# Two-layer transformer: int8 and ternary MLPs, masked cross-attention, routed experts

A Trainium2 kernel in Tile, and a series of changes to it. Each change is traced through the code, then its result is given.

The kernel keeps four residual tiles `X[b]` in the `const` pool. Layer 0, with pools `w0` and `l0` open, runs a smooth-quantised int8 gated block per batch and then a ternary-weight MLP; layer 1, with `l1` open after those two close, runs cross-attention over four groups of four heads and then eight experts with top-2 routing. TensorE does matmuls and transposes into the PSUM tags `acc` and `tp` (four slots each), ScalarE and VectorE evacuate PSUM, GpSimd does SBUF-only elementwise work, and DMA loads weights into shared tags. Tile generates all semaphores from the tile accesses, and a slot passes to the next tile of its tag once every accessor of the old one is done. The page "SBUF — State Buffer" of the Trainium skill gives 224 KiB per partition less 16 KiB of descriptor scratch, so about 208 KiB, of which `const` takes 49.97 and `small` 9.5.

## The inputs

The reference program's inputs, by name, type and shape:

~~~text
x: float32 [4, 512, 512]
fside_BxS2xS2_0: float32 [4, 512, 512]
ctx_1024: float32 [4, 512, 256]
mask_BxS2_bf1: bool [4, 512]
g_xattn: float32 [2]
g_ffn: float32 [2]
L0_ffn_w_fc: float32 [1280, 512]
L0_ffn_w_proj: float32 [512, 1280]
L1_xattn_Wq: float32 [512, 2048]
L1_xattn_Wk: float32 [256, 1024]
L1_xattn_Wv: float32 [256, 1024]
L1_xattn_Wo: float32 [2048, 512]
L1_ffn_router_w: float32 [8, 512]
L1_ffn_norm_w: float32 [512]
L1_ffn_gate_w: float32 [8, 512, 256]
L1_ffn_up_w: float32 [8, 512, 256]
L1_ffn_down_w: float32 [8, 256, 512]
~~~

## The kernel

This version passes the check below.

~~~python
import math
from contextlib import ExitStack
import concourse.bass as bass
import concourse.tile as tile
from concourse import mybir
from concourse.masks import make_identity
from concourse._compat import with_exitstack
F32 = mybir.dt.float32
BF16 = mybir.dt.bfloat16
AF = mybir.ActivationFunctionType
ALU = mybir.AluOpType
AX = mybir.AxisListType
P = 128
B, S, D = 4, 512, 512
NT = S // P
KD = D // P
LN_EPS = 1e-5
Q_EPS = 1e-6
QMAX = 127.0
ROUND = 12582912.0
INNER = 256
HF = 1280
NH = HF // P
NHEAD, NKV, HD = 16, 8, 128
DC = 256
KC = DC // P
HG = 4
NG = NHEAD // HG
KVG = NKV // NG
MASKED = -1.0e30
NE, TOPK, FE = 8, 2, 256
NF = FE // P
RMS_EPS = 1e-6
MOE_SCALE = NE / TOPK
@with_exitstack
def kernel_body(
    ctx: ExitStack,
    tc: tile.TileContext,
    x: bass.AP,
    fside: bass.AP,
    cvec: bass.AP,
    mask: bass.AP,
    g_xattn: bass.AP,
    g_ffn: bass.AP,
    w_fc: bass.AP,
    w_proj: bass.AP,
    wq: bass.AP,
    wk: bass.AP,
    wv: bass.AP,
    wo: bass.AP,
    router_w: bass.AP,
    norm_w: bass.AP,
    gate_w: bass.AP,
    up_w: bass.AP,
    down_w: bass.AP,
    out: bass.AP,
):
    nc = tc.nc
    cp = ctx.enter_context(tc.tile_pool(name="const", bufs=1))
    sm = ctx.enter_context(tc.tile_pool(name="small", bufs=4))
    acc_p = ctx.enter_context(tc.tile_pool(name="acc", bufs=4, space=bass.MemoryType.PSUM))
    tp_p = ctx.enter_context(tc.tile_pool(name="tp", bufs=4, space=bass.MemoryType.PSUM))
    ident = cp.tile([P, P], F32, name="ident")
    make_identity(nc, ident)
    ones = cp.tile([P, P], F32, name="ones")
    nc.gpsimd.memset(ones, 1.0)
    X = []
    for b in range(B):
        X.append(cp.tile([P, NT, D], F32, name=f"x{b}"))
    ctxT = [cp.tile([P, KC, S], F32, name=f"ctxT{b}") for b in range(B)]
    def rows(t):
        return t.rearrange("(t p) k -> p t k", p=P)
    nc.sync.dma_start(X[0], rows(x[0]))
    gates = cp.tile([P, 4], F32, name="gates")
    nc.sync.dma_start(gates[:, 0:2], g_xattn.partition_broadcast(P))
    nc.sync.dma_start(gates[:, 2:4], g_ffn.partition_broadcast(P))
    tg = cp.tile([P, 4], F32, name="tg")
    nc.scalar.activation(tg, gates, AF.Tanh)
    tg_xa0, tg_xa1, tg_ff0, tg_ff1 = (tg[:, i : i + 1] for i in range(4))
    turn = [0]
    def evacuate(dst, src):
        turn[0] ^= 1
        if turn[0]:
            nc.scalar.copy(dst, src)
        else:
            nc.vector.tensor_copy(dst, src)
    def acc_tile():
        return acc_p.tile([P, 512], F32, tag="acc", name="acc")
    def tp_tile():
        return tp_p.tile([P, 512], F32, tag="tp", name="tp")
    def small(n, tag):
        return sm.tile([P, n], F32, tag=tag, name=tag)
    def sqrt_of(v, n, tag):
        y0 = small(n, tag + "_y0")
        nc.scalar.activation(y0, v, AF.Sqrt)
        r = small(n, tag + "_r")
        nc.vector.reciprocal(r, y0)
        d = small(n, tag + "_d")
        nc.vector.tensor_tensor(d, v, r, ALU.mult)
        nc.vector.tensor_tensor(d, d, y0, ALU.subtract)
        y = small(n, tag + "_y")
        nc.vector.scalar_tensor_tensor(y, d, 0.5, y0, ALU.mult, ALU.add)
        return y
    def layer_norm(b, dst):
        mv = sm.tile([P, NT, 2], F32, tag="ln_mv", name="ln_mv")
        for t in range(NT):
            st = small(6, "ln_st")
            nc.vector.bn_stats(st, X[b][:, t, :])
            nc.vector.bn_aggr(mv[:, t, :], st)
        ve = small(NT, "ln_ve")
        nc.vector.tensor_scalar_add(ve, mv[:, :, 1], LN_EPS)
        sd = sqrt_of(ve, NT, "ln")
        rstd = small(NT, "ln_rstd")
        nc.vector.reciprocal(rstd, sd)
        for t in range(NT):
            nc.vector.tensor_scalar(
                dst[:, t, :], X[b][:, t, :], mv[:, t, 0:1], rstd[:, t : t + 1], ALU.subtract, ALU.mult
            )
    def transposed(src, k):
        tp = tp_tile()
        for t in range(NT):
            nc.tensor.transpose(tp[:, t * P : (t + 1) * P], src[:, t, k * P : (k + 1) * P], ident)
        return tp
    def row_of(cols, n, pool):
        dg = pool.tile([P, 512], F32, tag="dg", name="dg")
        for i in range(n):
            nc.gpsimd.tensor_scalar(dg[:, i * P : (i + 1) * P], ident, cols[:, i : i + 1], None, ALU.mult)
        ps = tp_tile()
        nc.tensor.matmul(ps[:, : n * P], lhsT=ones, rhs=dg[:, : n * P], start=True, stop=True)
        return ps
    with tc.tile_pool(name="w0", bufs=1) as w0, tc.tile_pool(name="l0", bufs=2) as l0:
        def quantize(src, kt, scale_row, dst, tag):
            k = kt * P
            for t in range(NT):
                nc.vector.tensor_tensor(src[:, t, :], src[:, t, :], scale_row[:, :k], ALU.mult)
            mx = small(NT, tag + "_mx")
            nc.vector.tensor_reduce(mx, src, AX.X, ALU.max, apply_absolute_value=True)
            sc = small(NT, tag + "_sc")
            nc.vector.tensor_scalar(sc, mx, Q_EPS, 1.0 / QMAX, ALU.max, ALU.mult)
            rs = small(NT, tag + "_rs")
            nc.vector.reciprocal(rs, sc)
            for t in range(NT):
                nc.vector.tensor_scalar(src[:, t, :], src[:, t, :], rs[:, t : t + 1], QMAX, ALU.mult, ALU.min)
            nc.vector.tensor_scalar(src, src, -QMAX, ROUND, ALU.max, ALU.add)
            for i in range(kt):
                tp = transposed(src, i)
                nc.scalar.activation(dst[:, i, :], tp, AF.Copy, bias=-ROUND)
            return sc
        def smooth_quant(a, w, kt, tag):
            am = small(2 * kt, tag + "_am")
            for i in range(kt):
                nc.vector.tensor_reduce(
                    am[:, i : i + 1], transposed(a, i), AX.X, ALU.max, apply_absolute_value=True
                )
                nc.vector.tensor_reduce(
                    am[:, kt + i : kt + i + 1], transposed(w, i), AX.X, ALU.max, apply_absolute_value=True
                )
            nc.vector.tensor_scalar_max(am, am, Q_EPS)
            q = small(kt, tag + "_q")
            nc.vector.reciprocal(q, am[:, kt:])
            nc.vector.tensor_tensor(q, am[:, :kt], q, ALU.mult)
            s = sqrt_of(q, kt, tag + "_s")
            nc.vector.tensor_scalar_max(s, s, Q_EPS)
            rs = small(kt, tag + "_rs")
            nc.vector.reciprocal(rs, s)
            rs_row = row_of(rs, kt, l0)
            s_row = row_of(s, kt, l0)
            aT = l0.tile([P, kt, S], BF16, tag=f"q{kt}", name="aT", bufs=3)
            wT = l0.tile([P, kt, S], BF16, tag=f"q{kt}", name="wT", bufs=3)
            a_sc = quantize(a, kt, rs_row, aT, tag + "a")
            w_sc = quantize(w, kt, s_row, wT, tag + "w")
            w_row = l0.tile([P, 512], F32, tag="w_row", name="w_row")
            nc.scalar.copy(w_row, row_of(w_sc, NT, l0))
            return aT, wT, a_sc, w_row
        def load_int8_weights(b):
            fs = l0.tile([P, NT, D], F32, tag="b8", name=f"fs{b}", bufs=5)
            nc.sync.dma_start(fs, rows(fside[b]))
            cr = l0.tile([P, NT, DC], F32, tag="cr", name=f"cr{b}")
            nc.sync.dma_start(cr, rows(cvec[b]))
            return fs, cr
        def int8_block(b, fs, cr):
            xn = l0.tile([P, NT, D], F32, tag="b8", name=f"xq{b}", bufs=5)
            layer_norm(b, xn)
            for i in range(KC):
                evacuate(ctxT[b][:, i, :], transposed(cr, i))
            aT, wT, a_sc, w_row = smooth_quant(xn, fs, KD, "up")
            act = l0.tile([P, NT, INNER], F32, tag="act", name="act", bufs=1)
            for t in range(NT):
                ps = acc_tile()
                for i in range(KD):
                    nc.tensor.matmul(
                        ps, lhsT=aT[:, i, t * P : (t + 1) * P], rhs=wT[:, i, :], start=(i == 0), stop=(i == KD - 1)
                    )
                h = l0.tile([P, 512], F32, tag="h", name="h")
                nc.vector.scalar_tensor_tensor(h, ps, a_sc[:, t : t + 1], w_row, ALU.mult, ALU.mult)
                nc.scalar.activation(act[:, t, :], h[:, :INNER], AF.Silu)
                nc.gpsimd.tensor_tensor(act[:, t, :], act[:, t, :], h[:, INNER:], ALU.mult)
            aT, wT, a_sc, w_row = smooth_quant(act, cr, INNER // P, "dn")
            gsc = small(NT, "gsc")
            nc.vector.tensor_scalar(gsc, a_sc, tg_xa0, None, ALU.mult)
            for t in range(NT):
                ps = acc_tile()
                for i in range(INNER // P):
                    nc.tensor.matmul(
                        ps,
                        lhsT=aT[:, i, t * P : (t + 1) * P],
                        rhs=wT[:, i, :],
                        start=(i == 0),
                        stop=(i == INNER // P - 1),
                    )
                y = l0.tile([P, 512], F32, tag="h", name="y")
                nc.vector.scalar_tensor_tensor(y, ps, gsc[:, t : t + 1], w_row, ALU.mult, ALU.mult)
                nc.gpsimd.tensor_tensor(X[b][:, t, :], X[b][:, t, :], y, ALU.add)
        fcT = w0.tile([P, KD, HF], F32, name="fcT")
        pjT = w0.tile([P, NH, D], F32, name="pjT")
        def load_transposed(src, dst, n_rows, n_cols):
            step = min(4, n_cols)
            for r in range(n_rows):
                st = l0.tile([P, HF], F32, tag="b8", name="stage", bufs=5)
                nc.scalar.dma_start(st[:, : n_cols * P], src[r * P : (r + 1) * P, :])
                for c0 in range(0, n_cols, step):
                    n = min(step, n_cols - c0)
                    tp = tp_tile()
                    for c in range(n):
                        nc.tensor.transpose(
                            tp[:, c * P : (c + 1) * P], st[:, (c0 + c) * P : (c0 + c + 1) * P], ident
                        )
                    evacuate(
                        dst[:, c0 : c0 + n, r * P : (r + 1) * P],
                        tp[:, : n * P].rearrange("p (c k) -> p c k", k=P),
                    )
        def ternarize(w, n, k, tag):
            part = small(n + 1, tag + "_part")
            nc.vector.tensor_reduce(part[:, :n], w, AX.X, ALU.add, apply_absolute_value=True)
            nc.vector.tensor_reduce(part[:, n:], part[:, :n], AX.X, ALU.add)
            ps = acc_tile()
            nc.tensor.matmul(ps[:, 0:1], lhsT=ones, rhs=part[:, n:], start=True, stop=True)
            mean = small(1, tag + "_mean")
            nc.vector.tensor_scalar(mean, ps[:, 0:1], 1.0 / (HF * D), 1e-5, ALU.mult, ALU.max)
            thr = small(2, tag + "_thr")
            nc.vector.tensor_scalar(thr[:, 0:1], mean, 0.7, None, ALU.mult)
            nc.vector.tensor_scalar(thr[:, 1:2], mean, -0.7, None, ALU.mult)
            for i in range(n):
                lo = l0.tile([P, HF], F32, tag="b8", name="lo", bufs=5)
                nc.vector.tensor_scalar(lo[:, :k], w[:, i, :], thr[:, 1:2], mean, ALU.is_lt, ALU.mult)
                nc.vector.tensor_scalar(w[:, i, :], w[:, i, :], thr[:, 0:1], mean, ALU.is_gt, ALU.mult)
                nc.gpsimd.tensor_tensor(w[:, i, :], w[:, i, :], lo[:, :k], ALU.subtract)
        def ternary_block(b):
            xn = l0.tile([P, NT, D], F32, tag="b8", name=f"xf{b}", bufs=5)
            layer_norm(b, xn)
            xT = l0.tile([P, KD, S], F32, tag="b8", name=f"xfT{b}", bufs=5)
            for i in range(KD):
                evacuate(xT[:, i, :], transposed(xn, i))
            hs = []
            for j in range(NH):
                ps = acc_tile()
                for i in range(KD):
                    nc.tensor.matmul(
                        ps, lhsT=fcT[:, i, j * P : (j + 1) * P], rhs=xT[:, i, :], start=(i == 0), stop=(i == KD - 1)
                    )
                h = l0.tile([P, S], F32, tag="hT", name="hT", bufs=10)
                nc.scalar.activation(h, ps, AF.Relu)
                nc.gpsimd.tensor_tensor(h, h, h, ALU.mult)
                hs.append(h)
            for t in range(NT):
                ps = acc_tile()
                for j in range(NH):
                    nc.tensor.matmul(
                        ps, lhsT=hs[j][:, t * P : (t + 1) * P], rhs=pjT[:, j, :], start=(j == 0), stop=(j == NH - 1)
                    )
                nc.vector.scalar_tensor_tensor(X[b][:, t, :], ps, tg_ff0, X[b][:, t, :], ALU.mult, ALU.add)
        int8_block(0, *load_int8_weights(0))
        load_transposed(w_fc, fcT, NH, KD)
        load_transposed(w_proj, pjT, KD, NH)
        ternarize(fcT, KD, HF, "fc")
        ternarize(pjT, NH, D, "pj")
        for b in range(1, B):
            nc.sync.dma_start(X[b], rows(x[b]))
            int8_block(b, *load_int8_weights(b))
            ternary_block(b - 1)
        ternary_block(B - 1)
    l1 = ctx.enter_context(tc.tile_pool(name="l1", bufs=2))
    def normed(b):
        xn = l1.tile([P, NT, D], F32, tag="xn", name=f"xn{b}", bufs=1)
        layer_norm(b, xn)
        xT = l1.tile([P, KD, S], F32, tag=f"xT{b}", name=f"xT{b}", bufs=1)
        for i in range(KD):
            evacuate(xT[:, i, :], transposed(xn, i))
        return xn, xT
    mask_u8 = l1.tile([P, B * S], mybir.dt.uint8, name="mask_u8", bufs=1)
    nc.sync.dma_start(mask_u8, mask.rearrange("b s -> (b s)").partition_broadcast(P))
    mask_b = l1.tile([P, B, S], BF16, name="mask_b", bufs=1)
    nc.vector.tensor_scalar(
        mask_b.rearrange("p b s -> p (b s)"), mask_u8, -MASKED, MASKED, ALU.mult, ALU.add
    )
    seen = cp.tile([P, B], F32, name="seen")
    nc.vector.tensor_reduce(seen, mask_u8.rearrange("p (b s) -> p b s", b=B), AX.X, ALU.max)
    def load_group(g):
        c0 = g * HG * HD
        k0 = g * KVG * HD
        tq = l1.tile([P, KD, HG * HD], F32, tag="w8", name=f"wq{g}", bufs=4)
        nc.sync.dma_start(tq, wq[:, c0 : c0 + HG * HD].rearrange("(k p) n -> p k n", p=P))
        tkv = l1.tile([P, 2, KC, KVG * HD], F32, tag="w4", name=f"wkv{g}", bufs=2)
        nc.sync.dma_start(tkv[:, 0], wk[:, k0 : k0 + KVG * HD].rearrange("(k p) n -> p k n", p=P))
        nc.sync.dma_start(tkv[:, 1], wv[:, k0 : k0 + KVG * HD].rearrange("(k p) n -> p k n", p=P))
        to = l1.tile([P, HG, D], F32, tag="w8", name=f"wo{g}", bufs=4)
        nc.sync.dma_start(to, wo[c0 : c0 + HG * HD, :].rearrange("(h p) n -> p h n", p=P))
        return tq, tkv, to
    def keys_values(b, tkv):
        kT = l1.tile([P, KVG, S], F32, tag="kT", name="kT")
        for j in range(KVG):
            ps = acc_tile()
            for i in range(KC):
                nc.tensor.matmul(
                    ps,
                    lhsT=tkv[:, 0, i, j * HD : (j + 1) * HD],
                    rhs=ctxT[b][:, i, :],
                    start=(i == 0),
                    stop=(i == KC - 1),
                )
            evacuate(kT[:, j, :], ps)
        v = l1.tile([P, NT, KVG * HD], F32, tag="v", name="v")
        for t in range(NT):
            ps = acc_tile()
            for i in range(KC):
                nc.tensor.matmul(
                    ps[:, : KVG * HD],
                    lhsT=ctxT[b][:, i, t * P : (t + 1) * P],
                    rhs=tkv[:, 1, i, :],
                    start=(i == 0),
                    stop=(i == KC - 1),
                )
            evacuate(v[:, t, :], ps[:, : KVG * HD])
        return kT, v
    def attention_weights(b, xT, tq, kT, h):
        ps = acc_tile()
        for i in range(KD):
            nc.tensor.matmul(
                ps, lhsT=tq[:, i, h * HD : (h + 1) * HD], rhs=xT[:, i, :], start=(i == 0), stop=(i == KD - 1)
            )
        qT = l1.tile([P, S], F32, tag="qT", name="qT")
        nc.scalar.mul(qT, ps, 1.0 / math.sqrt(HD))
        nmax = small(NT, "nmax")
        total = small(NT, "total")
        es = []
        for t in range(NT):
            ps = acc_tile()
            nc.tensor.matmul(
                ps, lhsT=qT[:, t * P : (t + 1) * P], rhs=kT[:, h * KVG // HG, :], start=True, stop=True
            )
            e = l1.tile([P, S], F32, tag="e", name="e", bufs=8)
            nc.vector.tensor_tensor_reduce(
                e, ps, mask_b[:, b, :], -1.0, 3.0e38, ALU.add, ALU.min, nmax[:, t : t + 1]
            )
            nc.scalar.activation(
                e, e, AF.Exp, bias=nmax[:, t : t + 1], scale=-1.0, accum_out=total[:, t : t + 1]
            )
            es.append(e)
        rt = small(NT, "rt")
        nc.vector.reciprocal(rt, total)
        nc.vector.tensor_scalar(rt, rt, seen[:, b : b + 1], None, ALU.mult)
        for t in range(NT):
            nc.gpsimd.tensor_scalar(es[t], es[t], rt[:, t : t + 1], None, ALU.mult)
        return es
    def attend(es, v, h):
        eT = []
        for s in range(NT):
            tp = tp_tile()
            for t in range(NT):
                nc.tensor.transpose(tp[:, t * P : (t + 1) * P], es[t][:, s * P : (s + 1) * P], ident)
            et = l1.tile([P, S], F32, tag="eT", name="eT", bufs=5)
            evacuate(et, tp)
            eT.append(et)
        ps = acc_tile()
        j = h * KVG // HG
        for s in range(NT):
            nc.tensor.matmul(
                ps, lhsT=v[:, s, j * HD : (j + 1) * HD], rhs=eT[s], start=(s == 0), stop=(s == NT - 1)
            )
        oT = l1.tile([P, S], F32, tag="oT", name="oT", bufs=8)
        evacuate(oT, ps)
        return oT
    def project(b, oTs, to):
        for t in range(NT):
            ps = acc_tile()
            for h in range(HG):
                nc.tensor.matmul(
                    ps, lhsT=oTs[h][:, t * P : (t + 1) * P], rhs=to[:, h, :], start=(h == 0), stop=(h == HG - 1)
                )
            nc.vector.scalar_tensor_tensor(X[b][:, t, :], ps, tg_xa1, X[b][:, t, :], ALU.mult, ALU.add)
    groups = {0: load_group(0)}
    xTs = [normed(b)[1] for b in range(B)]
    pending = None
    oTs = []
    def finish(p):
        es, v, h, b, to = p
        oTs.append(attend(es, v, h))
        if h == HG - 1:
            project(b, oTs, to)
            oTs.clear()
    for g in range(NG):
        tq, tkv, to = groups.pop(g)
        if g + 1 < NG:
            groups[g + 1] = load_group(g + 1)
        for b in range(B):
            kT, v = keys_values(b, tkv)
            for h in range(HG):
                es = attention_weights(b, xTs[b], tq, kT, h)
                if pending is not None:
                    finish(pending)
                pending = (es, v, h, b, to)
    finish(pending)
    rw = l1.tile([NE, D], F32, tag="e", name="rw", bufs=8)
    nc.sync.dma_start(rw, router_w)
    nw = l1.tile([NE, D], F32, tag="e", name="nw", bufs=8)
    nc.sync.dma_start(nw, norm_w.partition_broadcast(NE))
    nc.gpsimd.tensor_tensor(rw, rw, nw, ALU.mult)
    rwT = cp.tile([P, KD, NE], F32, name="rwT")
    tp = tp_tile()
    for i in range(KD):
        nc.tensor.transpose(tp[:, i * NE : (i + 1) * NE], rw[:, i * P : (i + 1) * P], ident[:NE, :NE])
    nc.vector.tensor_copy(rwT, tp[:, : KD * NE].rearrange("p (k e) -> p k e", e=NE))
    before = cp.tile([P, NE, NE], F32, name="before")
    nc.gpsimd.memset(before, 0.0)
    for e in range(1, NE):
        nc.gpsimd.memset(before[:, e, :e], 1.0)
    def load_expert(e):
        gu = l1.tile([P, 2, KD, FE], F32, tag="w8", name=f"gu{e}", bufs=4)
        nc.sync.dma_start(gu[:, 0], gate_w[e].rearrange("(k p) f -> p k f", p=P))
        nc.sync.dma_start(gu[:, 1], up_w[e].rearrange("(k p) f -> p k f", p=P))
        dn = l1.tile([P, NF, D], F32, tag="w4", name=f"dn{e}", bufs=2)
        nc.sync.dma_start(dn, down_w[e].rearrange("(k p) d -> p k d", p=P))
        return gu, dn
    def route(b, xn, xT):
        ss = small(NT, "ss")
        for t in range(NT):
            sq = l1.tile([P, D], F32, tag="e", name="sq", bufs=8)
            nc.scalar.activation(sq, xn[:, t, :], AF.Square, accum_out=ss[:, t : t + 1])
        nc.vector.tensor_scalar(ss, ss, 1.0 / D, RMS_EPS, ALU.mult, ALU.add)
        rms = sqrt_of(ss, NT, "rms")
        rr = small(NT, "rr")
        nc.vector.reciprocal(rr, rms)
        pr = sm.tile([P, NT, NE], F32, tag="pr", name="pr")
        for t in range(NT):
            ps = acc_tile()
            for i in range(KD):
                nc.tensor.matmul(
                    ps[:, :NE], lhsT=xT[:, i, t * P : (t + 1) * P], rhs=rwT[:, i, :], start=(i == 0), stop=(i == KD - 1)
                )
            nc.vector.tensor_scalar(pr[:, t, :], ps[:, :NE], rr[:, t : t + 1], None, ALU.mult)
        def wide(s):
            return s.unsqueeze(2).to_broadcast([P, NT, NE])
        mx = small(NT, "r_mx")
        nc.vector.tensor_reduce(mx, pr, AX.X, ALU.max)
        nc.vector.tensor_tensor(pr, pr, wide(mx), ALU.subtract)
        nc.scalar.activation(pr, pr, AF.Exp)
        nc.vector.tensor_reduce(mx, pr, AX.X, ALU.add)
        nc.vector.reciprocal(mx, mx)
        nc.vector.tensor_tensor(pr, pr, wide(mx), ALU.mult)
        rank = sm.tile([P, NT, NE], F32, tag="rank", name="rank")
        for t in range(NT):
            mine = pr[:, t, :].unsqueeze(2).to_broadcast([P, NE, NE])
            other = pr[:, t, :].unsqueeze(1).to_broadcast([P, NE, NE])
            ahead = sm.tile([P, NE, NE], F32, tag="ahead", name="ahead")
            nc.vector.tensor_tensor(ahead, other, mine, ALU.is_equal)
            nc.vector.tensor_tensor(ahead, ahead, before, ALU.mult)
            more = sm.tile([P, NE, NE], F32, tag="more", name="more")
            nc.vector.tensor_tensor(more, other, mine, ALU.is_gt)
            nc.vector.tensor_tensor(ahead, ahead, more, ALU.add)
            nc.vector.tensor_reduce(rank[:, t, :], ahead, AX.X, ALU.add)
        cw = cp.tile([P, NT, NE], F32, name=f"cw{b}")
        nc.vector.scalar_tensor_tensor(cw, rank, TOPK - 0.5, pr, ALU.is_lt, ALU.mult)
        nc.vector.tensor_reduce(mx, cw, AX.X, ALU.add)
        nc.vector.reciprocal(mx, mx)
        nc.vector.tensor_scalar(mx, mx, MOE_SCALE, tg_ff1, ALU.mult, ALU.mult)
        nc.vector.tensor_tensor(cw, cw, wide(mx), ALU.mult)
        return cw
    def expert_hidden(xT, gu):
        hs = []
        for f in range(NF):
            ps = []
            for u in range(2):
                pt = acc_tile()
                for i in range(KD):
                    nc.tensor.matmul(
                        pt,
                        lhsT=gu[:, u, i, f * P : (f + 1) * P],
                        rhs=xT[:, i, :],
                        start=(i == 0),
                        stop=(i == KD - 1),
                    )
                ps.append(pt)
            h = l1.tile([P, S], F32, tag="oT", name="hid", bufs=8)
            nc.scalar.activation(h, ps[0], AF.Silu)
            nc.vector.tensor_tensor(h, h, ps[1], ALU.mult)
            hs.append(h)
        return hs
    def expert_out(b, e, hs, dn, cw):
        for t in range(NT):
            ps = acc_tile()
            for f in range(NF):
                nc.tensor.matmul(
                    ps, lhsT=hs[f][:, t * P : (t + 1) * P], rhs=dn[:, f, :], start=(f == 0), stop=(f == NF - 1)
                )
            nc.vector.scalar_tensor_tensor(
                X[b][:, t, :], ps, cw[:, t, e : e + 1], X[b][:, t, :], ALU.mult, ALU.add
            )
        if e == NE - 1:
            nc.sync.dma_start(rows(out[b]), X[b])
    experts = {0: load_expert(0)}
    xTs, cws = [], []
    for b in range(B):
        xn, xT = normed(b)
        xTs.append(xT)
        cws.append(route(b, xn, xT))
    pending = None
    for e in range(NE):
        gu, dn = experts.pop(e)
        if e + 1 < NE:
            experts[e + 1] = load_expert(e + 1)
        for b in range(B):
            hs = expert_hidden(xTs[b], gu)
            if pending is not None:
                expert_out(*pending)
            pending = (b, e, hs, dn, cws[b])
    expert_out(*pending)
_INS = [
    "x", "fside_BxS2xS2_0", "ctx_1024", "mask_BxS2_bf1", "g_xattn", "g_ffn",
    "L0_ffn_w_fc", "L0_ffn_w_proj",
    "L1_xattn_Wq", "L1_xattn_Wk", "L1_xattn_Wv", "L1_xattn_Wo",
    "L1_ffn_router_w", "L1_ffn_norm_w", "L1_ffn_gate_w", "L1_ffn_up_w", "L1_ffn_down_w",
]
_OUTS = [((4, 512, 512), "float32")]
def kernel(**inputs):
    import numpy as _np
    import concourse.bacc as _bacc
    import concourse.tile as _tile
    from concourse import mybir as _mybir
    from concourse.bass_utils import run_bass_kernel_spmd as _run
    nc = _bacc.Bacc("TRN2", target_bir_lowering=False, num_devices=1)
    arrays, args = {}, []
    for name in _INS:
        a = _np.ascontiguousarray(inputs[name])
        if a.dtype == _np.bool_:
            a = a.view(_np.uint8)
        arrays[f"in_{name}_dram"] = a
        args.append(nc.dram_tensor(f"in_{name}_dram", a.shape, _mybir.dt.from_np(a.dtype), kind="ExternalInput").ap())
    for i, (shape, dtype) in enumerate(_OUTS):
        dt = _mybir.dt.from_np(_np.dtype(dtype))
        args.append(nc.dram_tensor(f"out_{i}_dram", shape, dt, kind="ExternalOutput").ap())
    with _tile.TileContext(nc) as tc:
        kernel_body(tc, *args)
    r = _run(nc, [arrays], core_ids=[0])
    got = tuple(r.results[0][f"out_{i}_dram"] for i in range(len(_OUTS)))
    return got[0]
~~~

## The check

Each version is built for the chip and then run in the instruction-level simulator with its race detector on. The run must end, and the outputs must be finite and agree with the reference within bounds. A version can fail by a data race (a PSUM bank conflict among them), a semaphore race, a deadlock, NaN or inf, wrong values, a read of memory that it has not written, or a refusal by the build. The simulator fills memory that was never written with NaN and refuses most reads of bytes that still belong to an earlier tile. Tile gives a tile its slot at its first write; tiles of one tag take their slots in the order in which the code first writes them, while other ready work may be reordered; a deadlock over slots is found when the kernel is built.

## Change 1, to the kernel above

~~~diff
--- before.py
+++ after.py
@@ -368,7 +368,7 @@
             tp = tp_tile()
             for t in range(NT):
                 nc.tensor.transpose(tp[:, t * P : (t + 1) * P], es[t][:, s * P : (s + 1) * P], ident)
-            et = l1.tile([P, S], F32, tag="eT", name="eT", bufs=5)
+            et = l1.tile([P, S], F32, tag="eT", name="eT", bufs=6)
             evacuate(et, tp)
             eT.append(et)
         ps = acc_tile()
~~~

The change gives tag `eT` in pool `l1` six slots instead of five. Two things are to be checked: whether `l1` with one more 2 KiB slot per partition fits in SBUF beside `const` and `small`, and whether the four `eT` tiles of one `attend` call keep their slots until its last matmul has read them.

The tags of `l1` take, in KiB per partition: `xn` 8, `xT0` to `xT3` 32, `mask_u8` 2, `mask_b` 4, `w8` 4 × 8 = 32, `w4` 2 × 4 = 8, `kT` 8, `v` 8, `qT` 4, `e` 8 × 2 = 16, `oT` 8 × 2 = 16, and `eT` now 6 × 2 = 12. That is 150 KiB.

Beside it stay `const` and `small`. `const` holds `X` 32, `ctxT` 16, `ident` and `ones` 1, and 992 bytes of small tiles: 49.97 KiB. `small` holds fifty tags of four 32-byte slots, `pj_part` at 4 × 64, `pr` and `rank` at 4 × 128, `ahead` and `more` at 4 × 256: 9.5 KiB. 208 − 59.47 leaves 148.53 KiB, and 150 does not go in.

The slot lifetimes are in order. One `attend` writes four `eT` tiles, and its matmul loop over `s` is their only reader, so six slots cover the four live tiles. The pool `l1` is what cannot be placed.

Verdict: the build refuses it.

Result: the version was refused by the build.

~~~text
ValueError: Not enough space for pool "l1" with 150 kb per partition, max_allocated=0 in MemoryType.SB. There was 148.375 kb per partition left
  Pool allocated at kernel.py:282
  line 552, in kernel: kernel_body(tc, *args)
~~~

## Change 2, to the kernel above

~~~diff
--- before.py
+++ after.py
@@ -129,10 +129,10 @@
         nc.tensor.matmul(ps[:, : n * P], lhsT=ones, rhs=dg[:, : n * P], start=True, stop=True)
         return ps
     with tc.tile_pool(name="w0", bufs=1) as w0, tc.tile_pool(name="l0", bufs=2) as l0:
-        def quantize(src, kt, scale_row, dst, tag):
+        def quantize(eng, src, kt, scale_row, dst, tag):
             k = kt * P
             for t in range(NT):
-                nc.vector.tensor_tensor(src[:, t, :], src[:, t, :], scale_row[:, :k], ALU.mult)
+                eng.tensor_tensor(src[:, t, :], src[:, t, :], scale_row[:, :k], ALU.mult)
             mx = small(NT, tag + "_mx")
             nc.vector.tensor_reduce(mx, src, AX.X, ALU.max, apply_absolute_value=True)
             sc = small(NT, tag + "_sc")
@@ -147,6 +147,7 @@
                 nc.scalar.activation(dst[:, i, :], tp, AF.Copy, bias=-ROUND)
             return sc
         def smooth_quant(a, w, kt, tag):
+            k = kt * P
             am = small(2 * kt, tag + "_am")
             for i in range(kt):
                 nc.vector.tensor_reduce(
@@ -163,12 +164,13 @@
             nc.vector.tensor_scalar_max(s, s, Q_EPS)
             rs = small(kt, tag + "_rs")
             nc.vector.reciprocal(rs, s)
+            s_row = l0.tile([P, 512], F32, tag="s_row", name="s_row", bufs=1)
+            nc.scalar.copy(s_row[:, :k], row_of(s, kt, l0)[:, :k])
             rs_row = row_of(rs, kt, l0)
-            s_row = row_of(s, kt, l0)
             aT = l0.tile([P, kt, S], BF16, tag=f"q{kt}", name="aT", bufs=3)
             wT = l0.tile([P, kt, S], BF16, tag=f"q{kt}", name="wT", bufs=3)
-            a_sc = quantize(a, kt, rs_row, aT, tag + "a")
-            w_sc = quantize(w, kt, s_row, wT, tag + "w")
+            a_sc = quantize(nc.vector, a, kt, rs_row, aT, tag + "a")
+            w_sc = quantize(nc.gpsimd, w, kt, s_row, wT, tag + "w")
             w_row = l0.tile([P, 512], F32, tag="w_row", name="w_row")
             nc.scalar.copy(w_row, row_of(w_sc, NT, l0))
             return aT, wT, a_sc, w_row
@@ -269,7 +271,8 @@
                         ps, lhsT=hs[j][:, t * P : (t + 1) * P], rhs=pjT[:, j, :], start=(j == 0), stop=(j == NH - 1)
                     )
                 nc.vector.scalar_tensor_tensor(X[b][:, t, :], ps, tg_ff0, X[b][:, t, :], ALU.mult, ALU.add)
-        int8_block(0, *load_int8_weights(0))
+        loaded = {0: load_int8_weights(0)}
+        int8_block(0, *loaded[0])
         load_transposed(w_fc, fcT, NH, KD)
         load_transposed(w_proj, pjT, KD, NH)
         ternarize(fcT, KD, HF, "fc")
~~~

The change moves the scale multiply of `w` in `quantize` to `nc.gpsimd`, copies the `s` row into an SBUF tile `s_row`, and names the first load `loaded`. Two things are to be checked: whether every operand of the GpSimd multiply lies in SBUF with all columns it reads already written, and whether the single `s_row` slot is released between successive `smooth_quant` calls without a deadlock.

In `quantize(nc.gpsimd, w, ...)` the multiply reads `src`, which is `fs` or `cr` in `l0`, and `scale_row[:, :k]`, which is `s_row` in `l0`. The page "PSUM — Partial Sum Buffer" of the Trainium skill bars GpSimd from PSUM, and no operand lies there. `row_of(s, kt, l0)` writes `kt * P` columns by one matmul with `start=True`, ScalarE copies exactly `[:, :k]`, and the multiply reads the same `k`: 512 for "up", 256 for "dn". Columns 256 to 511 of the "dn" tile are unwritten and unread.

Eight calls, two per batch, pass through the one `s_row` slot. Each next `nc.scalar.copy` waits for the four GpSimd multiplies of the call before. Those need only that call's own `s_row`, the loaded `w`, and the earlier transposes that read `w`; nothing written after the waiting copy feeds them, so no circle closes.

The added slot is 2 KiB: `l0` goes from 102 to 104 against 108.53 free. `loaded[0]` unpacks to the same two tiles, and slot release follows accessors, not Python names.

Verdict: it passes the check.

Result: the version passed the check.

## Change 3, to the kernel above

~~~diff
--- before.py
+++ after.py
@@ -269,7 +269,8 @@
                         ps, lhsT=hs[j][:, t * P : (t + 1) * P], rhs=pjT[:, j, :], start=(j == 0), stop=(j == NH - 1)
                     )
                 nc.vector.scalar_tensor_tensor(X[b][:, t, :], ps, tg_ff0, X[b][:, t, :], ALU.mult, ALU.add)
-        int8_block(0, *load_int8_weights(0))
+        loaded = {0: load_int8_weights(0)}
+        int8_block(0, *loaded[0])
         load_transposed(w_fc, fcT, NH, KD)
         load_transposed(w_proj, pjT, KD, NH)
         ternarize(fcT, KD, HF, "fc")
@@ -287,9 +288,9 @@
         for i in range(KD):
             evacuate(xT[:, i, :], transposed(xn, i))
         return xn, xT
-    mask_u8 = l1.tile([P, B * S], mybir.dt.uint8, name="mask_u8", bufs=1)
+    mask_u8 = cp.tile([P, B * S], mybir.dt.uint8, name="mask_u8")
     nc.sync.dma_start(mask_u8, mask.rearrange("b s -> (b s)").partition_broadcast(P))
-    mask_b = l1.tile([P, B, S], BF16, name="mask_b", bufs=1)
+    mask_b = cp.tile([P, B, S], BF16, name="mask_b")
     nc.vector.tensor_scalar(
         mask_b.rearrange("p b s -> p (b s)"), mask_u8, -MASKED, MASKED, ALU.mult, ALU.add
     )
~~~

The change allocates `mask_u8` and `mask_b` from the `const` pool instead of `l1`, and passes the first block's loads through a dict `loaded`. Two things are to be checked: whether `int8_block(0, ...)` still receives the same `fs` and `cr` tiles, and whether the larger `const` pool fits in SBUF while `w0` and `l0` are open.

`load_int8_weights(0)` returns the tuple `fs, cr`. It is stored under key 0, and `int8_block(0, *loaded[0])` unpacks that same tuple, so `fs` and `cr` are the tiles the two `nc.sync.dma_start` calls wrote. The dict outlives the call, but a tile's release depends on its accessors, not on a Python reference, so the `b8` and `cr` slots come free as their last readers end.

`mask_u8` is `B * S` = 2048 bytes, 2 KiB, and `mask_b` is 2048 BF16 values, 4 KiB. `const` has `bufs=1`, so it grows by 6 KiB. With `w0` and `l0` open, the space beyond the old `const` and `small` must hold 6 + 40 + 102 = 148 KiB. Those two pools took 59.47 of 208 KiB, leaving 148.53, and it fits.

In layer 1, `l1` drops from 148 to 142 KiB while `const` holds the 6, again 148. Each mask tile has one name, one slot and one writer before its readers: the `tensor_scalar` and the `seen` reduction for `mask_u8`, `tensor_tensor_reduce` for `mask_b`.

Verdict: it passes the check.

Result: the version passed the check.

## Change 4, on top of change 2

~~~diff
--- before.py
+++ after.py
@@ -140,8 +140,8 @@
             rs = small(NT, tag + "_rs")
             nc.vector.reciprocal(rs, sc)
             for t in range(NT):
-                nc.vector.tensor_scalar(src[:, t, :], src[:, t, :], rs[:, t : t + 1], QMAX, ALU.mult, ALU.min)
-            nc.vector.tensor_scalar(src, src, -QMAX, ROUND, ALU.max, ALU.add)
+                eng.tensor_scalar(src[:, t, :], src[:, t, :], rs[:, t : t + 1], QMAX, ALU.mult, ALU.min)
+            eng.tensor_scalar(src, src, -QMAX, ROUND, ALU.max, ALU.add)
             for i in range(kt):
                 tp = transposed(src, i)
                 nc.scalar.activation(dst[:, i, :], tp, AF.Copy, bias=-ROUND)
@@ -167,21 +167,21 @@
             s_row = l0.tile([P, 512], F32, tag="s_row", name="s_row", bufs=1)
             nc.scalar.copy(s_row[:, :k], row_of(s, kt, l0)[:, :k])
             rs_row = row_of(rs, kt, l0)
-            aT = l0.tile([P, kt, S], BF16, tag=f"q{kt}", name="aT", bufs=3)
-            wT = l0.tile([P, kt, S], BF16, tag=f"q{kt}", name="wT", bufs=3)
+            aT = l0.tile([P, kt, S], BF16, tag=f"aT{kt}", name="aT")
+            wT = l0.tile([P, kt, S], BF16, tag=f"wT{kt}", name="wT")
             a_sc = quantize(nc.vector, a, kt, rs_row, aT, tag + "a")
             w_sc = quantize(nc.gpsimd, w, kt, s_row, wT, tag + "w")
             w_row = l0.tile([P, 512], F32, tag="w_row", name="w_row")
             nc.scalar.copy(w_row, row_of(w_sc, NT, l0))
             return aT, wT, a_sc, w_row
         def load_int8_weights(b):
-            fs = l0.tile([P, NT, D], F32, tag="b8", name=f"fs{b}", bufs=5)
+            fs = l0.tile([P, NT, D], F32, tag="b8", name=f"fs{b}", bufs=6)
             nc.sync.dma_start(fs, rows(fside[b]))
             cr = l0.tile([P, NT, DC], F32, tag="cr", name=f"cr{b}")
             nc.sync.dma_start(cr, rows(cvec[b]))
             return fs, cr
         def int8_block(b, fs, cr):
-            xn = l0.tile([P, NT, D], F32, tag="b8", name=f"xq{b}", bufs=5)
+            xn = l0.tile([P, NT, D], F32, tag="b8", name=f"xq{b}", bufs=6)
             layer_norm(b, xn)
             for i in range(KC):
                 evacuate(ctxT[b][:, i, :], transposed(cr, i))
@@ -218,7 +218,7 @@
         def load_transposed(src, dst, n_rows, n_cols):
             step = min(4, n_cols)
             for r in range(n_rows):
-                st = l0.tile([P, HF], F32, tag="b8", name="stage", bufs=5)
+                st = l0.tile([P, HF], F32, tag="b8", name="stage", bufs=6)
                 nc.scalar.dma_start(st[:, : n_cols * P], src[r * P : (r + 1) * P, :])
                 for c0 in range(0, n_cols, step):
                     n = min(step, n_cols - c0)
@@ -243,14 +243,14 @@
             nc.vector.tensor_scalar(thr[:, 0:1], mean, 0.7, None, ALU.mult)
             nc.vector.tensor_scalar(thr[:, 1:2], mean, -0.7, None, ALU.mult)
             for i in range(n):
-                lo = l0.tile([P, HF], F32, tag="b8", name="lo", bufs=5)
+                lo = l0.tile([P, HF], F32, tag="b8", name="lo", bufs=6)
                 nc.vector.tensor_scalar(lo[:, :k], w[:, i, :], thr[:, 1:2], mean, ALU.is_lt, ALU.mult)
                 nc.vector.tensor_scalar(w[:, i, :], w[:, i, :], thr[:, 0:1], mean, ALU.is_gt, ALU.mult)
                 nc.gpsimd.tensor_tensor(w[:, i, :], w[:, i, :], lo[:, :k], ALU.subtract)
         def ternary_block(b):
-            xn = l0.tile([P, NT, D], F32, tag="b8", name=f"xf{b}", bufs=5)
+            xn = l0.tile([P, NT, D], F32, tag="b8", name=f"xf{b}", bufs=6)
             layer_norm(b, xn)
-            xT = l0.tile([P, KD, S], F32, tag="b8", name=f"xfT{b}", bufs=5)
+            xT = l0.tile([P, KD, S], F32, tag="b8", name=f"xfT{b}", bufs=6)
             for i in range(KD):
                 evacuate(xT[:, i, :], transposed(xn, i))
             hs = []
@@ -260,7 +260,7 @@
                     nc.tensor.matmul(
                         ps, lhsT=fcT[:, i, j * P : (j + 1) * P], rhs=xT[:, i, :], start=(i == 0), stop=(i == KD - 1)
                     )
-                h = l0.tile([P, S], F32, tag="hT", name="hT", bufs=10)
+                h = l0.tile([P, S], F32, tag="hT", name="hT", bufs=11)
                 nc.scalar.activation(h, ps, AF.Relu)
                 nc.gpsimd.tensor_tensor(h, h, h, ALU.mult)
                 hs.append(h)
@@ -290,9 +290,9 @@
         for i in range(KD):
             evacuate(xT[:, i, :], transposed(xn, i))
         return xn, xT
-    mask_u8 = l1.tile([P, B * S], mybir.dt.uint8, name="mask_u8", bufs=1)
+    mask_u8 = cp.tile([P, B * S], mybir.dt.uint8, name="mask_u8")
     nc.sync.dma_start(mask_u8, mask.rearrange("b s -> (b s)").partition_broadcast(P))
-    mask_b = l1.tile([P, B, S], BF16, name="mask_b", bufs=1)
+    mask_b = cp.tile([P, B, S], BF16, name="mask_b")
     nc.vector.tensor_scalar(
         mask_b.rearrange("p b s -> p (b s)"), mask_u8, -MASKED, MASKED, ALU.mult, ALU.add
     )
@@ -371,7 +371,7 @@
             tp = tp_tile()
             for t in range(NT):
                 nc.tensor.transpose(tp[:, t * P : (t + 1) * P], es[t][:, s * P : (s + 1) * P], ident)
-            et = l1.tile([P, S], F32, tag="eT", name="eT", bufs=5)
+            et = l1.tile([P, S], F32, tag="eT", name="eT", bufs=6)
             evacuate(et, tp)
             eT.append(et)
         ps = acc_tile()
@@ -413,9 +413,9 @@
                     finish(pending)
                 pending = (es, v, h, b, to)
     finish(pending)
-    rw = l1.tile([NE, D], F32, tag="e", name="rw", bufs=8)
+    rw = cp.tile([NE, D], F32, name="rw")
     nc.sync.dma_start(rw, router_w)
-    nw = l1.tile([NE, D], F32, tag="e", name="nw", bufs=8)
+    nw = cp.tile([NE, D], F32, name="nw")
     nc.sync.dma_start(nw, norm_w.partition_broadcast(NE))
     nc.gpsimd.tensor_tensor(rw, rw, nw, ALU.mult)
     rwT = cp.tile([P, KD, NE], F32, name="rwT")
~~~

The change moves the rest of `w`'s scaling to GpSimd, splits the `aT`/`wT` tag, adds slots to `b8`, `hT` and `eT`, and puts the mask, `rw` and `nw` tiles in `const`. Two things are to be checked: whether all pools open at once fit in SBUF in both layers, and whether each `aT` and `wT` slot is released before its tag needs it again.

`const` gains `mask_u8` 2, `mask_b` 4, `rw` 2 and `nw` 2 KiB; the last two use 8 partitions, but their bytes are reserved on all 128. It becomes 59.97 KiB. With `small` 9.5 and `w0` 40 (`fcT` 20, `pjT` 20), 98.53 of 208 KiB remain for `l0`.

`l0` now holds `dg` 4, `aT4` and `wT4` 8 each, `aT2` and `wT2` 4 each, `w_row` 4, `s_row` 2, `b8` 6 × 8 = 48, `cr` 8, `act` 4, `h` 4 and `hT` 11 × 2 = 22: 120 KiB. It cannot be placed. `l1` is a second fault: 148 − 6 + 2 = 144 KiB against 208 − 69.47 = 138.53. `l0` is opened first in the code, so it is met first.

The slots of `aT` and `wT` are in order: each split tag has the pool's two, each `smooth_quant` call takes one, and the third tile of a tag waits only for matmuls of an earlier `int8_block`. The layer 0 pools alone sink this version.

Verdict: the build refuses it.

Result: the version was refused by the build.

~~~text
ValueError: Not enough space for pool "l0" with 120 kb per partition, max_allocated=0 in MemoryType.SB. There was 98.375 kb per partition left
  Pool allocated at kernel.py:131
  line 555, in kernel: kernel_body(tc, *args)
~~~

## Change 5, on top of change 2

~~~diff
--- before.py
+++ after.py
@@ -140,8 +140,8 @@
             rs = small(NT, tag + "_rs")
             nc.vector.reciprocal(rs, sc)
             for t in range(NT):
-                nc.vector.tensor_scalar(src[:, t, :], src[:, t, :], rs[:, t : t + 1], QMAX, ALU.mult, ALU.min)
-            nc.vector.tensor_scalar(src, src, -QMAX, ROUND, ALU.max, ALU.add)
+                eng.tensor_scalar(src[:, t, :], src[:, t, :], rs[:, t : t + 1], QMAX, ALU.mult, ALU.min)
+            eng.tensor_scalar(src, src, -QMAX, ROUND, ALU.max, ALU.add)
             for i in range(kt):
                 tp = transposed(src, i)
                 nc.scalar.activation(dst[:, i, :], tp, AF.Copy, bias=-ROUND)
@@ -271,8 +271,7 @@
                         ps, lhsT=hs[j][:, t * P : (t + 1) * P], rhs=pjT[:, j, :], start=(j == 0), stop=(j == NH - 1)
                     )
                 nc.vector.scalar_tensor_tensor(X[b][:, t, :], ps, tg_ff0, X[b][:, t, :], ALU.mult, ALU.add)
-        loaded = {0: load_int8_weights(0)}
-        int8_block(0, *loaded[0])
+        int8_block(0, *load_int8_weights(0))
         load_transposed(w_fc, fcT, NH, KD)
         load_transposed(w_proj, pjT, KD, NH)
         ternarize(fcT, KD, HF, "fc")
~~~

The change runs `quantize`'s clamp and `ROUND` addition on `eng`, so on GpSimd for `w`, and drops the `loaded` dict. Two things are to be checked: whether GpSimd's `tensor_scalar` takes these SBUF operands and rounds the `ROUND` sum as the reference requires, and whether `transposed` reads `src` only after the GpSimd writes to it have completed.

For `w`, `src` is `fs` or `cr` and `rs` is a `small` tile, all in SBUF; the other operands are immediates. After the multiply, `min` and `max`, values lie in [−127, 127], and adding `ROUND` = 1.5 × 2^23 puts them between 12582785 and 12583039, where fp32 neighbours are 1 apart. The "GPSIMD Engine Reference" of the Trainium skill says the ordinary elementwise path computes in fp32, so the stored sum is an integer on the grid VectorE used. ScalarE's `bias=-ROUND` recovers it exactly, and BF16 holds every integer up to 127.

The four multiplies with `rs` wait for VectorE's `reciprocal`, which follows the `mx` reduction over `src`, so no unreduced value is overwritten. One `eng.tensor_scalar(src, src, -QMAX, ROUND, ALU.max, ALU.add)` then writes all of `src`; every transpose reads a slice of it, and Tile makes TensorE wait for that instruction's completion, which the same page defines as all eight cores' writes landed. Each core touches only its own 16 partitions throughout.

`*load_int8_weights(0)` passes the same two tiles, and no pool changes size.

Verdict: it passes the check.

Result: the version passed the check.

## Change 6, to the kernel above

~~~diff
--- before.py
+++ after.py
@@ -258,7 +258,7 @@
                     nc.tensor.matmul(
                         ps, lhsT=fcT[:, i, j * P : (j + 1) * P], rhs=xT[:, i, :], start=(i == 0), stop=(i == KD - 1)
                     )
-                h = l0.tile([P, S], F32, tag="hT", name="hT", bufs=10)
+                h = l0.tile([P, S], F32, tag="hT", name="hT", bufs=11)
                 nc.scalar.activation(h, ps, AF.Relu)
                 nc.gpsimd.tensor_tensor(h, h, h, ALU.mult)
                 hs.append(h)
~~~

The change gives tag `hT` in pool `l0` eleven slots instead of ten. Two things are to be checked: whether the ten `hT` tiles in `hs` keep their slots until the last projection matmul of their `ternary_block` has read them, and whether `l0` with the added 2 KiB per partition fits in SBUF beside `w0`, `const` and `small`.

One `ternary_block` makes `NH` = 10 `hT` tiles, each written by the `AF.Relu` activation and squared in place by GpSimd. The projection reads `hs[j]` for all ten `j` at every `t`, so all ten live until `t = 3`; eleven slots hold them. The eleventh slot takes `j = 0` of the next block. Its `j = 1` takes the first tile's slot, freed after the matmul `t = 3`, `j = 0`. The projection up to that matmul needs the ten written tiles, `pjT` and its `acc` tiles. The four projection `acc` tiles are first written before any `acc` tile of a later block, so a later Relu waiting for an `hT` slot cannot hold back the `acc` slots they need.

A slot is `S * 4` = 2 KiB. `l0` becomes dg 4 + q4 12 + q2 6 + w_row 4 + b8 40 + cr 8 + act 4 + h 4 + hT 22 = 104 KiB. `const` 49.97, `small` 9.5 and `w0` 40 leave 108.53 of 208 KiB, so it fits. The tag has this single `tile()` call, so no other `bufs` contradicts 11.

Verdict: it passes the check.

Result: the version passed the check.

## Change 7, on top of change 5

~~~diff
--- before.py
+++ after.py
@@ -271,7 +271,8 @@
                         ps, lhsT=hs[j][:, t * P : (t + 1) * P], rhs=pjT[:, j, :], start=(j == 0), stop=(j == NH - 1)
                     )
                 nc.vector.scalar_tensor_tensor(X[b][:, t, :], ps, tg_ff0, X[b][:, t, :], ALU.mult, ALU.add)
-        int8_block(0, *load_int8_weights(0))
+        loaded = {0: load_int8_weights(0)}
+        int8_block(0, *loaded[0])
         load_transposed(w_fc, fcT, NH, KD)
         load_transposed(w_proj, pjT, KD, NH)
         ternarize(fcT, KD, HF, "fc")
@@ -370,7 +371,7 @@
             tp = tp_tile()
             for t in range(NT):
                 nc.tensor.transpose(tp[:, t * P : (t + 1) * P], es[t][:, s * P : (s + 1) * P], ident)
-            et = l1.tile([P, S], F32, tag="eT", name="eT", bufs=5)
+            et = l1.tile([P, S], F32, tag="eT", name="eT", bufs=6)
             evacuate(et, tp)
             eT.append(et)
         ps = acc_tile()
@@ -412,9 +413,9 @@
                     finish(pending)
                 pending = (es, v, h, b, to)
     finish(pending)
-    rw = l1.tile([NE, D], F32, tag="e", name="rw", bufs=8)
+    rw = l1.tile([NE, D], F32, name="rw", bufs=1)
     nc.sync.dma_start(rw, router_w)
-    nw = l1.tile([NE, D], F32, tag="e", name="nw", bufs=8)
+    nw = l1.tile([NE, D], F32, name="nw", bufs=1)
     nc.sync.dma_start(nw, norm_w.partition_broadcast(NE))
     nc.gpsimd.tensor_tensor(rw, rw, nw, ALU.mult)
     rwT = cp.tile([P, KD, NE], F32, name="rwT")
~~~

The change passes the first loads through `loaded`, gives `eT` a sixth slot, and moves `rw` and `nw` from tag `e` to single-slot tags of their own in `l1`. Two things are to be checked: whether `rw` and `nw` are fully written before the multiply and transposes read them, and whether `l1` with these slots fits in SBUF beside `const` and `small`.

`rw` and `nw` are [8, 512] tiles. One `nc.sync.dma_start` fills each over all its rows and columns, `nw` through `partition_broadcast(NE)`. The GpSimd multiply reads both and writes `rw`, and the four transposes then read 128-column slices of `rw`. Tile orders each read after its writer's completion, so nothing unwritten is read.

Both tiles lose `tag="e"` and fall under their own names with one slot of 512 × 4 = 2 KiB. Only 8 partitions are used, but the bytes are reserved on all 128. Tag `e` keeps its eight slots for the `e` and `sq` tiles, so nothing is given back. `l1` then holds `xn` 8, four `xT` 32, masks 6, `w8` 32, `w4` 8, `kT` 8, `v` 8, `qT` 4, `e` 16, `eT` 12, `oT` 16, `rw` 2 and `nw` 2: 154 KiB.

`const` at 49.97 and `small` at 9.5 KiB leave 148.53 of 208. `l1` overshoots by more than 5 KiB and cannot be placed. The `loaded` dict only hands over the same tuple.

Verdict: the build refuses it.

Result: the version was refused by the build.

~~~text
ValueError: Not enough space for pool "l1" with 154 kb per partition, max_allocated=0 in MemoryType.SB. There was 148.375 kb per partition left
  Pool allocated at kernel.py:285
  line 555, in kernel: kernel_body(tc, *args)
~~~
